# A change to a kernel

A Trainium2 kernel in raw Bass. Each change is traced through the code before it is run; then its result is given, and at the end why.

## The inputs

From the reference program:

~~~python
kernel_name = 'mk_adaln_d1_jaxref_r4_bd4b18'
~~~

The reference program's inputs, by name, type and shape:

~~~text
L0_attn_x: float32 [8, 1024, 256]
L0_attn_A: float32 [256, 256]
L0_attn_B: float32 [256, 256]
L0_attn_C: float32 [256, 256]
L0_attn_gamma: float32 [256]
L0_attn_beta: float32 [256]
L0_ffn_wf: float32 [256, 256]
L0_ffn_uf: float32 [256, 256]
L0_ffn_bf: float32 [256]
L0_ffn_wi: float32 [256, 256]
L0_ffn_ui: float32 [256, 256]
L0_ffn_bi: float32 [256]
L0_ffn_wc: float32 [256, 256]
L0_ffn_uc: float32 [256, 256]
L0_ffn_bc: float32 [256]
L0_ffn_wo: float32 [256, 256]
L0_ffn_uo: float32 [256, 256]
L0_ffn_bo: float32 [256]
L0_ffn_in_c: float32 [256]
L0_c: float32 [8, 256]
L0_wmod: float32 [256, 1536]
~~~

## The kernel

This version passes the check below. Parts that the changes do not touch are left out, as marked.

~~~python
import concourse.bass as bass
from concourse import mybir
from contextlib import ExitStack
class At:
    def __init__(self, i, c):
        self.i, self.c = i, c
    def lin(self, k, c0=0):
        c = k * self.c + c0
        return c if isinstance(self.i, int) else self.i * (2 * k) + c
    def half(self, k, back, c0=0):
        c = k * ((self.c - back) // 2) + c0
        return c if isinstance(self.i, int) else self.i * k + c
def adaln_kernel(nc, x, A, B, C, gamma, beta, wf, uf, bf, wi, ui, bi, wc, uc, bc, wo, uo, bo, in_c, cond, wmod, out):
    f32 = mybir.dt.float32
    f32r = mybir.dt.float32r
    i32 = mybir.dt.int32
    ALU = mybir.AluOpType
    ACT = mybir.ActivationFunctionType
    AX = mybir.AxisListType
    P = 128
    NB, S, D = x.shape
    K = P // NB
    L = S // K
    H = D // P
    SKIP = 18
    PAIRS = L // 2
    SP0 = SKIP // 2
    RP1 = PAIRS - SP0
    W = 2 * D
    EPS = 1e-5
    TOL = 2.0 ** -18
    R1LAG = 5
    UNITS1 = PAIRS + 4
    EARLY = ["B", "A", "C"]
    LATE = ["wf", "wi", "wc", "uf", "ui", "uc", "wo", "uo"]
    FIRST = ["cond", "ca", "x0", "sa", "B", "x1", "A", "x2", "wm1", "x3", "wm2", "x4", "C", "x5"]
    LOADS = {3: ["bias"], 4: ["x6"], 5: ["x7", "wf"], 6: ["wi"], 7: ["wc"], 8: ["uf"], 9: ["ui"], 10: ["uc"],
             11: ["wo"], 12: ["uo"], 26: ["tabs"]}
    PEELED = 18
    RAW = 12
    THREE = 8
    TB = 16
    NT = L // TB
    HT = TB // 2
    POS = TB * K
    ML = 8
    XL = 10
    OL = XL + 9
    NU = NT * NB
    AP = UNITS1 - RP1 - R1LAG
    U0 = AP - 1
    KEPT = RP1 + SP0 - AP
    LATE1 = {28: (0,), 32: (1,), 33: (2, 3), 34: (4, 5), 35: (6, 7)}
    CSEQ = [(0, 0, 0, 7), (0, 0, 2, 7), (0, 1, 0, 8), (0, 0, 4, 8), (0, 0, 6, 8), (0, 1, 2, 9), (0, 1, 4, 10), (0, 1, 6, 11)]
    CSEQ += [(T, j, 2 * q, 8 * T + 4 + 4 * j + q) for T in range(1, NT) for j in range(2) for q in range(4)]
    UNITS2 = NU + XL + 1
    NWX = 11
    LAST = NU - NB
    ON_POOL = (LAST, LAST + 2)
    HELD = NU - 4
    ON_DVE = (LAST + 1, LAST + 3, HELD, HELD + 1, HELD + 2)
    STORES = (LAST + 1, LAST + 3, HELD, LAST, HELD + 1, HELD + 2, LAST + 2)
    TANHS = (LAST + 1, LAST + 3, LAST, HELD, LAST + 2, HELD + 1, HELD + 2)
# ... lines 64 to 67 left out
    h_park = nc.dram_tensor("h_park", [L, P, D], f32, kind="Internal").ap()
    h_park_t = h_park.rearrange("t (b k) d -> b t k d", b=NB)
    rows_d = nc.dram_tensor("rows_d", [NB, 4, D], f32, kind="Internal").ap()
    ctx = ExitStack()
    with ctx:
        def sb(name, shape, dt=f32):
            return ctx.enter_context(nc.sbuf_tensor(name, shape, dt))
        def sem(name):
            return ctx.enter_context(nc.semaphore(name))
# ... lines 77 to 80 left out
        AT = sb("AT", [P, H, D])
        uoT = sb("uoT", [P, H, D])
        SPLIT = ["C", "wf", "wi", "wc", "uf", "ui", "uc", "wo"]
# ... lines 84 to 134 left out
        def htok(p):
            return hin[:, p % 3 if p < THREE else p % 2, :]
# ... lines 137 to 141 left out
        at = RAW * W
        raw = {n: state[:, at + i * W:at + (i + 1) * W].rearrange("p (m d) -> p m d", m=H) for i, n in enumerate(EARLY)}
        at += len(EARLY) * W
        for i, n in enumerate(LATE):
            raw[n] = wx[:, i, :].rearrange("p (m d) -> p m d", m=H)
        rows = wx[0:NB, len(LATE):len(LATE) + 2, :].rearrange("b i (j d) -> b (i j) d", j=2)
# ... lines 148 to 161 left out
        def bank(name):
            return ctx.enter_context(nc.psum_tensor(name, [P, 512], f32))
        psWR, psOF = (ctx.enter_context(nc.psum_tensor(n, [P, 2 * 512], f32)) for n in ("psWR", "psOF"))
# ... lines 165 to 167 left out
        BANK = {"B": psI, "A": psG, "C": psI}
        LBANK = (psG, psI)
# ... lines 170 to 262 left out
        s_U = sem("s_U")
        s_u = sem("s_u")
        s_W = sem("s_W")
        s_wx = sem("s_wx")
# ... lines 267 to 269 left out
        s_cl = sem("s_cl")
        s_Ul = sem("s_Ul")
        s_uz = sem("s_uz")
        s_up = sem("s_up")
        s_ub = sem("s_ub")
# ... lines 275 to 287 left out
        of_middle = [*s_x, *s_tA, *s_tW, *s_h, s_r, s_pre, s_tanh, s_hsh, s_hsl, s_skip, s_C, s_z, s_stA, s_mvA, s_veA, s_rA, s_ngA, s_nA,
                     s_zn, s_xg, s_zg, s_x1, s_stB, s_mvB, s_veB, s_rB, s_ngB, s_nB, s_xn, s_T, s_hi, s_lo, *s_gate,
                     s_f, s_i, s_g, s_fc, s_ig, s_c, s_chi, s_clo, k_diff, k_sum]
        of_end = [s_U, s_u, s_W, s_wx, s_ua, s_ot, s_ob, s_cl, s_Ul, s_uz, s_up, s_ub, s_oz, s_tL, s_fin, s_fp, *s_tG, k_flag, s_apart]
        r_over = sem("r_over")
        r_next = sem("r_next")
        def ranges(cuts, end):
            return list(zip(cuts, cuts[1:] + [end]))
        RUNS1 = ranges([*range(PEELED), *range(RP1, UNITS1)], UNITS1)
        def walk(eng, runs, unit):
            for a, b in runs:
                n = (b - a) // 2
                if n < 2:
                    n = 0
                if n:
                    with eng.Fori(0, n) as i:
                        unit(At(i, a), a)
                        unit(At(i, a + 1), a + 1)
                for c in range(a + 2 * n, b):
                    unit(At(0, c), c)
        def pair1(v, ref, back):
            return v.lin(1, SP0 - back) if ref - back < RP1 else v.lin(1, -RP1 - back)
        def has(ref, first, n):
            return first <= ref < first + n
        def tile1(ref):
            return xpre[ref - 2] if 2 <= ref < 6 else xin[:, ref % 2, :]
        def sums1(q):
            return ((psW, psR), (psO, psF))[q % 2]
        def row(p, off=0, n=W):
            return state[:, bass.ds(p * W + off, n)]
        def xb_of(t, m):
            return state[:, (t // 2) * W + m * D + (t % 2) * P:(t // 2) * W + m * D + (t % 2 + 1) * P]
        def pair_of(t, first):
            return t[:, :, :, first:first + 2, :].rearrange("p m b t k -> p m b (t k)")
        def by_chunk(t):
            return t.rearrange("p (b k) -> p b k", b=NB)
        def by_half(t):
            return t.rearrange("p (m b k) -> p m b k", m=H, b=NB)
        def tiles_of(n):
            b = n % NB
            return state[:, (n // NB) * HT * W:(n // NB + 1) * HT * W].rearrange("p (j b d) -> p j b d", j=2, b=NB)[:, :, b, :]
        def two(t):
            return t.rearrange("p (j d) -> p j d", j=2)
        def both(t):
            return t.rearrange("p (o d) -> p o d", o=1).broadcast_to([P, 2, D])
        def projected(T, j, b=None):
            return 1 + max(c for c, (t, i, first, _) in enumerate(CSEQ) if (t, i) == (T, j) and b in (None, first))
        def gb_of(o):
            i = o - LAST
            if i < 0:
                return tG[:, o % 2, :]
            return hin[:, i // 2, i % 2 * D:(i % 2 + 1) * D] if i < 6 else xin[:, 0, (i - 6) * D:(i - 5) * D]
        def sum_of(o):
            return wx[:, o % NWX, :] if o < HELD else (psC, psO, psW, psR)[o - HELD][:, :]
        def tanh_of(o):
            if o < LAST or o in ON_POOL:
                return wx[:, o % NWX, :]
            return {LAST + 1: psI, LAST + 3: psT}[o][:, :] if o < HELD else sum_of(o)
        def split_of(n, few, state_of):
            if n < NU - 2:
                return few[:, n % 2, :, :]
            i = (n - NU + 2) * H * POS
            return state_of[:, 0].rearrange("p m b t k -> p (m b t k)")[:, i:i + H * POS].rearrange("p (k n) -> p k n", k=H)
        def hi_at(n):
            return split_of(n, hi, hsh)
        def lo_at(n):
            return split_of(n, lo, hsl)
        def part_of(n, i, m):
            banks = ((psF, psF), (psI, psT), (psG, psR))[i] if n == NU - 1 else ((psF, psI, psG)[i],) * H
            return banks[m][:, m * POS:(m + 1) * POS]
        def n_pre(t):
            return 2 * (t - 2 * AP)
        def n_chi(n):
            return n - n // NB + 1
        def apart(eng):
            eng.sem_inc(s_apart, 1)
        def rounds(eng, body, name):
            left = eng.alloc_register("rounds_" + name)
            eng.reg_mov(left, K)
            with eng.Fori(0, left) as r:
                body()
                eng.wait_ge(k_flag, 1)
                eng.reg_mov(left, eng.value_load(again[0:1, 0:1], min_val=0, max_val=K))
                eng.drain().then_inc(r_over, 1)
                eng.wait_ge(r_next, r + 1)
        block = ctx.enter_context(nc.Block())
        @block.sync
        def _(sp):
# ... lines 376 to 404 left out
            def unit1(v, ref):
                if has(ref, 8, PAIRS - 8):
                    sp.wait_ge(a_tmp, v.lin(2, -2))
                    p = pair1(v, ref, 0)
                    sp.dma_start(xin[:, ref % 2, :], x_v[:, bass.ds(p * W, W)]).then_inc(a_x[ref % 2], 16)
                if has(ref, 2, PAIRS):
                    sp.wait_ge(a_h, v.lin(2, -2))
                    p = pair1(v, ref, 2)
                    sp.dma_start(h_park[bass.ds(p * 2, 2), :, :].rearrange("t p d -> p t d"),
                                 two(htok(ref - 2))).then_inc(a_park3[(ref - 2) % 3] if ref - 2 < THREE else a_park[ref % 2], 16)
                for what in LOADS.get(ref, []):
                    load(what)
            def clear(sems):
                for s in sems:
                    sp.sem_clear(s)
            def steps(n, j):
                first = (n // NB) * TB + j * HT
                return slice(first, first + HT)
            def load_h(c):
                T, j, b, _ = CSEQ[c]
                if c >= 3:
                    sp.wait_ge(s_z, c - 2)
                for i in range(2):
                    sp.dma_start(hin[:, c % 3, i * D:(i + 1) * D],
                                 h_park_t[b + i, T * TB + j * HT:T * TB + (j + 1) * HT, :, :]).then_inc(s_h[c % 3], 16)
            def load_x(m):
                if m >= 2:
                    sp.wait_ge(s_x1, m - 1)
                for j in range(2):
                    sp.dma_start(xin[:, m % 2, j * D:(j + 1) * D],
                                 x_t[m % NB, steps(m, j), :, :]).then_inc(s_x[m % 2], 16)
                sp.dma_start(tA[:, m % 2, :],
                             rows_d[m % NB:m % NB + 1, 0:2, :].rearrange("o i d -> o (i d)").broadcast_to([P, W])
                             ).then_inc(s_tA[m % 2], 16)
            def load_w(n):
                if n == 0:
                    sp.wait_ge(q_wobd, 16)
                if n >= 2:
                    sp.wait_ge(s_wx, n - 1)
                sp.dma_start(tW[:, n % 2, :], rows_d[n % NB:n % NB + 1, 3, :].broadcast_to([P, D])).then_inc(s_tW[n % 2], 16)
            def load_g(o):
                if o >= 2:
                    sp.wait_ge(s_ob, o - 1)
                sp.dma_start(tG[:, o % 2, :], rows_d[o % NB:o % NB + 1, 2, :].broadcast_to([P, D])).then_inc(s_tG[o % 2], 16)
            def load_last():
                sp.wait_ge(s_z, len(CSEQ))
                sp.wait_ge(s_x1, NU)
                for i in range(3):
                    sp.dma_start(two(hin[:, i, :]), rows_d[2 * i:2 * i + 2, 2, :].rearrange("(o b) d -> o b d", o=1)
                                 .broadcast_to([P, 2, D])).then_inc(s_tL, 16)
                sp.dma_start(two(xin[:, 0, :]), rows_d[6:8, 2, :].rearrange("(o b) d -> o b d", o=1)
                             .broadcast_to([P, 2, D])).then_inc(s_tL, 16)
            def store(o):
                if o < LAST:
                    sp.wait_ge(s_fin, o + 1)
                elif o in ON_POOL:
                    sp.wait_ge(s_fp, ON_POOL.index(o) + 1)
                else:
                    sp.wait_ge(s_fin, LAST + ON_DVE.index(o) + 1)
                for j in range(2):
                    sp.dma_start(out_t[o % NB, steps(o, j), :, :],
                                 tiles_of(o)[:, j, :]).then_inc(s_out, 16)
            def unit2(u):
                if u == U0:
# ... lines 469 to 474 left out
                    load_h(4)
                for c, (_, _, _, at) in enumerate(CSEQ):
                    if c >= 5 and at == u + 2:
                        load_h(c)
# ... lines 479 to 499 left out
            with sp.Fori(0, left) as r:
# ... lines 501 to 512 left out
                for o in STORES:
                    store(o)
                for j, done, n in ((0, s_fin, LAST + len(ON_DVE) + 1), (1, s_fp, len(ON_POOL) + 1)):
                    sp.wait_ge(done, n)
                    sp.dma_start(out_t[(NU - 1) % NB, steps(NU - 1, j), :, :], tiles_of(NU - 1)[:, j, :]).then_inc(s_out, 16)
# ... lines 518 to 525 left out
        def _(pool):
# ... lines 527 to 536 left out
            def unit1(v, ref):
                if has(ref, 1, PAIRS):
                    pool.wait_ge(a_mv, v.lin(2))
                    pool.tensor_tensor(ve[:, :], mv[:, :, 1], epst[:, :], ALU.add).then_inc(a_ve, 1)
                    pool.wait_ge(a_ve, v.lin(1))
                    pool.tensor_tensor(rstd[:, :], ve[:, :], mhalf[:, :], ALU.pow).then_inc(a_rstd, 1)
                    if ref == 1:
                        pool.wait_ge(q_tab, 2)
                    for tt in range(2):
                        pool.wait_ge(a_sc, v.lin(2, tt - 1))
                        h = htok(ref - 1)[:, tt * D:(tt + 1) * D]
                        pool.tensor_tensor(h, h, sa, ALU.add).then_inc(a_h, 1)
            def low(p):
                if p == AP:
                    pool.wait_ge(s_hsl, AP)
                pool.wait_ge(s_hsh, p + 1)
                j, t = p // 4 % 2, p % 4 * 2
                pool.tensor_tensor(pair_of(hsl[:, j], t), pair_of(hs, 2 * p % 4), pair_of(hsh[:, j], t).bitcast(f32),
                                   ALU.subtract).then_inc(s_hsl, 1)
            def xg_of(m):
                pool.wait_ge(s_x[m % 2], 32 * (m // 2 + 1))
                pool.wait_ge(s_tA[m % 2], 16 * (m // 2 + 1))
                xg = two(xin[:, m % 2, :])
                pool.tensor_tensor(xg, xg, both(tA[:, m % 2, D:W]), ALU.add).then_inc(s_xg, 1)
            def unit2(u):
                m, o = u - ML, u - OL
# ... lines 563 to 565 left out
                if norm:
                    pool.wait_ge(s_mvA, 2 * m + 2)
                    pool.tensor_tensor(veA[:, :], mvA[:, :, 1], epst[:, :], ALU.add).then_inc(s_veA, 1)
                    pool.wait_ge(s_veA, m + 1)
                    pool.wait_ge(s_zn, 2 * m)
# ... lines 571 to 592 left out
                if has(o + 1, 0, LAST):
# ... lines 594 to 597 left out
                    pool.wait_ge(s_wx, o + 2)
                    pool.wait_ge(s_u, (o + 1) // NB + 1)
                    t = wx[:, (o + 1) % NWX, :]
                    pool.tensor_tensor(t, t, uvec[:, :], ALU.add).then_inc(s_ua, 1)
                if norm:
                    pool.wait_ge(s_mvB, 2 * m + 2)
                    pool.tensor_tensor(veB[:, :], mvB[:, :, 1], epst[:, :], ALU.add).then_inc(s_veB, 1)
                    pool.wait_ge(s_veB, m + 1)
                    pool.wait_ge(s_xn, 2 * m)
# ... lines 607 to 612 left out
            def last_outputs():
                pool.wait_ge(s_u, NT + 1)
                for o in ON_POOL:
                    pool.tensor_tensor(sum_of(o), sum_of(o), uvec[:, :], ALU.add).then_inc(s_up, 1)
                pool.wait_ge(s_tL, 16 * 4)
                for i, o in enumerate(ON_POOL):
                    t = two(tanh_of(o))
                    pool.wait_ge(s_ot, LAST + TANHS.index(o) + 1)
                    pool.tensor_tensor(t, t, both(gb_of(o)), ALU.mult).then_inc(s_ob, 1)
                    pool.wait_ge(s_ob, LAST + i + 1)
                    pool.tensor_tensor(tiles_of(o), t, tiles_of(o), ALU.add).then_inc(s_fp, 1)
                t = wx[:, (NU - 1) % NWX, D:W]
                pool.wait_ge(s_ot, LAST + len(TANHS) + 1)
                pool.tensor_tensor(t, t, gb_of(NU - 1), ALU.mult).then_inc(s_ob, 1)
                pool.wait_ge(s_ob, LAST + len(ON_POOL) + 1)
                pool.tensor_tensor(tiles_of(NU - 1)[:, 1, :], t, tiles_of(NU - 1)[:, 1, :], ALU.add).then_inc(s_fp, 1)
            def body():
                walk(pool, RUNS1, unit1)
                for u in range(U0, UNITS2):
                    unit2(u)
                last_outputs()
            rounds(pool, body, "pool")
        @block.scalar
        def _(act):
# ... lines 637 to 639 left out
            def weight(name):
                act.wait_ge(q_wT, EARLY.index(name) + 1)
                src = BANK[name][:, :].rearrange("p (k d) -> p k d", k=H)
                dst = whi[name] if name in whi else AT
                act.activation(dst[:, :, :], src, ACT.Copy).then_inc(q_whi, 1)
            def late(i):
                act.wait_ge(q_lT, i + 1)
                dst = whi[LATE[i]] if LATE[i] in whi else uoT
                act.activation(dst[:, :, :], LBANK[i % 2][:, :].rearrange("p (k d) -> p k d", k=H), ACT.Copy).then_inc(q_lhi, 1)
            def prepare():
                act.wait_ge(q_cond, 16)
                act.activation(csig, cn, ACT.Sigmoid).then_inc(q_sig, 1)
            def tanhs(v, tt):
                for m in range(H):
                    act.wait_ge(a_r, v.lin(4, -4 * R1LAG + 2 * tt + m + 1))
                    act.activation(hs[:, m, :, tt, :], by_chunk(sums1(v.c - R1LAG)[m][:, tt * P:(tt + 1) * P]), ACT.Tanh).then_inc(a_tanh, 1)
            def starts():
                for m in range(H):
                    act.activation(hs[:, m, :, 3, 1:K], by_chunk(sums1(RP1 - 1)[m][:, P:2 * P])[:, :, 0:K - 1], ACT.Tanh).then_inc(a_start, 1)
# ... lines 659 to 704 left out
            def summed(t):
                if t == 1:
                    act.wait_ge(a_end, 3)
                if t >= 4:
                    act.wait_ge(s_hsl, (t - 4) // 2 + 1)
                for m in range(H):
                    act.wait_ge(s_r, 2 * t + m + 1)
                    act.activation(hs[:, m, :, t % 4, :], by_chunk(sums1(RP1 + t // 2)[m][:, t % 2 * P:(t % 2 + 1) * P]), ACT.Tanh).then_inc(s_tanh, 1)
            def step(t):
                act.wait_ge(s_hsl, (t - 4) // 2 + 1)
                if t < 2 * XL:
                    for m in range(H):
                        act.wait_ge(s_pre, n_pre(t) + m + 1)
                        act.activation(hs[:, m, :, t % 4, :], by_chunk(pre[:, m * P:(m + 1) * P]), ACT.Tanh).then_inc(s_tanh, 1)
                else:
                    act.wait_ge(s_pre, n_pre(t) + 2)
                    act.activation(hs[:, :, :, t % 4, :], by_half(pre[:, :]), ACT.Tanh).then_inc(s_tanh, H)
            def high(p):
                act.wait_ge(s_tanh, 4 * p + 4)
                if p >= 8:
                    act.wait_ge(s_C, projected(p // 8 - 1, p // 4 % 2))
                j, t = p // 4 % 2, p % 4 * 2
                act.activation(pair_of(hsh[:, j], t), pair_of(hs, 2 * p % 4), ACT.Copy).then_inc(s_hsh, 1)
            def normal(dst, m, nm, rstd, done):
                for j in range(2):
                    act.activation(dst[:, j * D:(j + 1) * D], tiles_of(m)[:, j, :], ACT.Identity, bias=nm[:, j:j + 1],
                                   scale=rstd[:, j:j + 1]).then_inc(done, 1)
            def xn_of(m):
                act.wait_ge(s_nB, m + 1)
                act.wait_ge(s_T, m)
                normal(xn2, m, nmB, rstdB, s_xn)
            def ngA_of(m):
                act.wait_ge(s_mvA, 2 * m + 2)
                act.wait_ge(s_nA, m)
                act.activation(ngA[:, :], mvA[:, :, 0], ACT.Copy, scale=-1.0).then_inc(s_ngA, 1)
            def ng_of(m):
                act.wait_ge(s_mvB, 2 * m + 2)
                act.wait_ge(s_nB, m)
                act.activation(ngB[:, :], mvB[:, :, 0], ACT.Copy, scale=-1.0).then_inc(s_ngB, 1)
            def hi_of(n):
                act.wait_ge(s_T, n + 1)
                if n == 0:
                    act.wait_ge(q_cb, 2)
                if n >= NU - 2:
                    act.wait_ge(s_C, len(CSEQ))
                elif n >= 2:
                    act.wait_ge(s_W, n - 1)
                for k in range(H):
                    act.activation(hi_at(n)[:, k, :], psT[:, k * POS:(k + 1) * POS], ACT.Copy,
                                   scale=cb1T[:, k, n % NB:n % NB + 1]).then_inc(s_hi, 1)
            def gate(n, i):
                dst, src, fn, done = ((psF[:, :], psF, ACT.Sigmoid, s_f), (psI[:, :], psI, ACT.Sigmoid, s_i),
                                      (gg[:, :, :].rearrange("p m n -> p (m n)"), psG, ACT.Tanh, s_g))[i]
                act.wait_ge(s_gate[i], n + 1)
                for m in range(H):
                    act.activation(dst[:, m * POS:(m + 1) * POS], src[:, m * POS:(m + 1) * POS], fn,
                                   bias=biasT[:, i, m, n % NB:n % NB + 1]).then_inc(done, 1)
            def tanh_wx(o):
                act.wait_ge(s_ua, o + 1)
                act.activation(wx[:, o % NWX, :], wx[:, o % NWX, :], ACT.Tanh).then_inc(s_ot, 1)
            def last_gate(i, m):
                n, t = NU - 1, part_of(NU - 1, i, m)
                act.wait_ge(s_gate[i], n + 1 + m)
                act.activation(t if i == 1 else gg[:, m, :], t, ACT.Sigmoid if i == 1 else ACT.Tanh,
                               bias=biasT[:, i, m, n % NB:n % NB + 1]).then_inc(s_i if i == 1 else s_g, 1)
            def unit2(u):
                rec = has(u, AP, PAIRS - AP)
                m, n, o = u - ML, u - XL, u - OL
                if u == ML + 1:
                    ng_of(0)
                if rec:
                    step(2 * u)
                if n == 0:
                    act.wait_ge(q_bias0, 1)
                    gate(n, 0)
                if u == ML + 1:
                    xn_of(0)
                    high(ML)
                    ngA_of(1)
                if u == ML + 2:
                    ngA_of(2)
                if has(m - 1, 1, NU - 1):
                    xn_of(m - 1)
                if has(n - 1, 0, NU) and (n - 1) % NB < NB - 1:
                    act.wait_ge(s_c, n)
                    act.activation(chi[:, :, :], cst[:, :, :], ACT.Copy).then_inc(s_chi, 1)
                if has(o, 0, LAST - 1):
                    tanh_wx(o)
                if u == ML + 1:
                    step(2 * u + 1)
                    hi_of(0)
                if u == ML + 2:
                    step(2 * u + 1)
                if has(m, 0, NU):
                    if m not in (1, 2):
                        ngA_of(m)
                    act.wait_ge(s_nA, m + 1)
                    act.wait_ge(s_x1, m)
                    normal(zn, m, nmA, rstdA, s_zn)
                if rec and u not in (ML + 1, ML + 2):
                    step(2 * u + 1)
                if u == ML:
                    for i, src in enumerate((psW[0:NB, :], psI[0:NB, 0:D])):
                        act.wait_ge(q_gb, 3 + i)
                        act.activation(shr[:, 2 * i:2 * i + 2 - i, :], src.rearrange("b (i d) -> b i d", d=D), ACT.Copy).then_inc(q_shr, 1)
                if has(n + 1, 1, NU - 1):
                    hi_of(n + 1)
                if rec and u != ML:
                    high(u)
                if has(n, NB, LAST) and n % NB == 0:
                    g = n // NB - 1
                    act.wait_ge(s_U, g + 1)
                    act.wait_ge(s_ua, NB * g)
                    act.activation(uvec[:, :], psO[:, :], ACT.Copy).then_inc(s_u, 1)
                if has(n, 0, NU):
                    if n > 0:
                        act.wait_ge(s_c, n)
                        gate(n, 0)
                    if n < NU - 1:
                        gate(n, 1)
                        gate(n, 2)
                    else:
                        last_gate(1, 0)
                        tanh_wx(LAST - 1)
                        last_gate(2, 0)
                        last_gate(1, 1)
                        last_gate(2, 1)
                if has(m, 1, NU - 1):
                    ng_of(m)
            def last_outputs():
                act.wait_ge(s_ua, LAST)
                for j, src in enumerate((psF, psG)):
                    act.wait_ge(s_Ul, j + 1)
                    act.activation(uvec[:, j * D:(j + 1) * D], src[:, 0:D], ACT.Copy).then_inc(s_u, 1)
                for i, o in enumerate(TANHS):
                    if o in ON_POOL:
                        act.wait_ge(s_up, ON_POOL.index(o) + 1)
                    elif o < HELD:
                        act.wait_ge(s_uz, ON_DVE.index(o) + 1)
                    else:
                        act.wait_ge(s_ub, o - HELD + 1)
                    act.activation(tanh_of(o), tanh_of(o), ACT.Tanh).then_inc(s_ot, 1)
                act.wait_ge(s_ub, 4)
                act.activation(wx[:, (NU - 1) % NWX, D:W], psR[:, D:W], ACT.Tanh).then_inc(s_ot, 1)
                act.activation(psR[:, 0:D], psR[:, 0:D], ACT.Tanh).then_inc(s_ot, 1)
                act.wait_ge(s_fin, LAST + 1)
                for s in of_middle[0:len(of_middle) // 2]:
                    act.sem_clear(s)
            def body():
                prepare()
                walk(act, RUNS1, unit1)
                for u in range(U0, UNITS2):
                    unit2(u)
                last_outputs()
            rounds(act, body, "act")
        @block.vector
        def _(dve):
            dve.wait_ge(q_ident, 7)
            def halfw(t, tt):
                return t[:, tt * D:(tt + 1) * D]
            def prepare():
                dve.wait_ge(q_sig, 1)
                dve.tensor_tensor(csig, cn, csig, ALU.mult).then_inc(q_silu, 1)
                dve.wait_ge(q_scTp, 1)
                dve.tensor_copy(scE, psR[:, 0:H * NB].rearrange("p (k b o) -> p k b o", k=H, o=1)
                                .broadcast_to([P, H, NB, K])).then_inc(q_scT, 1)
                dve.tensor_copy(scT, psR[:, 0:H * NB].rearrange("p (k b) -> p k b", k=H)).then_inc(q_scT, 1)
                dve.wait_ge(a_x[0], 16)
                for tt in range(2):
                    dve.bn_stats(st[:, tt, :], halfw(xin[:, 0, :], tt)).then_inc(a_stats, 1)
                dve.wait_ge(a_stats, 2)
                apart(dve)
                for tt in range(2):
                    dve.bn_aggr(mv[:, tt, :], st[:, tt, :]).then_inc(a_mv, 1)
                dve.wait_ge(q_mod, 1)
                dve.tensor_scalar(ca1, psC[:, D:W], 1.0, None, ALU.add).then_inc(q_tab, 1)
                dve.wait_ge(q_tab, 1)
            def weight_low(i, name):
                dve.wait_ge(q_whi, EARLY.index(name) + 1)
                dve.tensor_tensor(wlo[name][:, :, :], BANK[name][:, :].rearrange("p (k d) -> p k d", k=H),
                                  whi[name][:, :, :].bitcast(f32), ALU.subtract).then_inc(q_wlo, 1)
            def split_tables():
                dve.wait_ge(q_bias, 16 * 7)
                dve.wait_ge(q_cb, 2)
                dve.tensor_copy(c0z[:, :, 0], c0[:, :]).then_inc(q_sbc, 1)
                dve.tensor_copy(sbT_hi[:, :, :], sbT[:, :, :]).then_inc(q_sbc, 1)
                dve.wait_ge(q_sbc, 1)
                dve.tensor_copy(c0z_hi[:, :, :], c0z[:, :, :]).then_inc(q_sbc, 1)
                dve.wait_ge(q_sbc, 2)
                dve.tensor_tensor(sbT_lo[:, :, :], sbT[:, :, :], sbT_hi[:, :, :].bitcast(f32), ALU.subtract).then_inc(q_sbc, 1)
                dve.wait_ge(q_sbc, 3)
                dve.tensor_tensor(c0z_lo[:, :, :], c0z[:, :, :], c0z_hi[:, :, :].bitcast(f32), ALU.subtract).then_inc(q_sbc, 1)
            def tables(i):
                g = i % 2
                given, sign, size = mods[:, 3 * g, :], signs[:, g, :], sizes[:, g, :]
                if i == 0:
                    dve.wait_ge(q_col, 2)
                elif i == 8:
                    dve.wait_ge(q_bias, 16 * 7)
                if i >= 2:
                    dve.wait_ge(q_colt, min(i - 1, 7))
                if i < 2:
                    dve.tensor_scalar(sign, given, 0.0, 2.0, ALU.is_ge, ALU.mult).then_inc(q_colt, 1)
                elif i < 4:
                    dve.scalar_tensor_tensor(size, sign, -1.0, given, ALU.add, ALU.mult).then_inc(q_colt, 1)
                elif i < 6:
                    dve.tensor_scalar(size, size, 0.25, None, ALU.max).then_inc(q_colt, 1)
                elif i < 8:
                    dve.scalar_tensor_tensor((size, rows[:, 2, :])[g], sign, -1.0, size, ALU.add, ALU.mult).then_inc(q_colt, 1)
                else:
                    dve.tensor_tensor(rows[:, g, :], sizes[:, 0, :], (gamma_b, beta_b)[g], ALU.mult).then_inc(q_colt, 1)
            def late(i):
                if LATE[i] not in wlo:
                    return
                dve.wait_ge(q_lhi, i + 1)
                dve.tensor_tensor(wlo[LATE[i]][:, :, :], LBANK[i % 2][:, :].rearrange("p (k d) -> p k d", k=H),
                                  whi[LATE[i]][:, :, :].bitcast(f32), ALU.subtract).then_inc(q_llo, 1)
            def unit1(v, ref):
# ... lines 923 to 925 left out
                def count(tt):
                    if has(ref, 1, PAIRS - 1):
                        if tt == 0:
                            if 2 <= ref < 6:
                                dve.wait_ge(a_xp[ref - 2], 16)
                            else:
                                dve.wait_ge(a_x[ref % 2], v.half(16, 0, 16 if ref < 2 else -16))
                            dve.wait_ge(a_mv, v.lin(2))
                            apart(dve)
                        dve.bn_stats(st[:, tt, :], halfw(tile1(ref), tt)).then_inc(a_stats, 1)
# ... lines 936 to 945 left out
                if norm:
# ... lines 947 to 954 left out
                    elif pair >= THREE:
                        dve.wait_ge(a_park[(ref - 1) % 2], v.half(16, 1, -8 * THREE))
                    for tt in range(2):
                        dve.wait_ge(a_mv, v.lin(2, tt - 1))
# ... lines 959 to 980 left out
                if ref == 9:
                    dve.wait_ge(q_rowT, 1)
                    dve.tensor_scalar(cb1T[:, :, :], psG[:, 0:H * NB].rearrange("p (m b) -> p m b", m=H), 1.0, None, ALU.add).then_inc(q_cb, 1)
                    dve.tensor_copy(sbT[:, :, :], psG[:, H * NB:2 * H * NB].rearrange("p (m b) -> p m b", m=H)).then_inc(q_cb, 1)
            def low(p):
                dve.wait_ge(s_hsh, p + 1)
                j, t = p // 4 % 2, p % 4 * 2
                dve.tensor_tensor(pair_of(hsl[:, j], t), pair_of(hs, 2 * p % 4), pair_of(hsh[:, j], t).bitcast(f32),
                                  ALU.subtract).then_inc(s_hsl, 1)
            def boundary():
                dve.wait_ge(a_tanh, 4 * RP1)
                dve.tensor_copy(by_half(h_end[:, :]), hs[:, :, :, 1, :]).then_inc(a_end, 1)
            def step(t):
                xb = state[:, (t // 2) * W:(t // 2 + 1) * W].rearrange("p (m t n) -> p m t n", m=H, t=2)[:, :, t % 2, :]
                if t < 2 * XL:
                    for m in range(H):
                        dve.wait_ge(s_r, 2 * t + m + 1)
                        dve.tensor_tensor(pre[:, m * P:(m + 1) * P], (psR, psF)[m][:, 0:P], xb[:, m, :], ALU.add).then_inc(s_pre, 1)
                else:
                    dve.wait_ge(s_r, 2 * t + 2)
                    dve.tensor_tensor(pre[:, :].rearrange("p (m n) -> p m n", m=H),
                                      psR[:, 0:D].rearrange("p (m n) -> p m n", m=H), xb, ALU.add).then_inc(s_pre, H)
            def z_of(c):
                T, j, b, _ = CSEQ[c]
                dve.wait_ge(s_C, c + 1)
                dve.wait_ge(s_h[c % 3], 32 * (c // 3 + 1))
                z = state[:, T * HT * W + (j * NB + b) * D:T * HT * W + (j * NB + b + 2) * D]
                dve.tensor_tensor(z, (psC, psO)[c % 2][:, :], hin[:, c % 3, :], ALU.add).then_inc(s_z, 1)
            def z_stats(c):
                T, j, b, _ = CSEQ[c]
                z = state[:, T * HT * W + (j * NB + b) * D:T * HT * W + (j * NB + b + 2) * D]
                dve.wait_ge(s_z, c + 1)
                apart(dve)
                for i in range(2):
                    dve.bn_stats(stA[:, T % 2, 2 * (b + i) + j, :], halfw(z, i)).then_inc(s_stA, 1)
            def projected_tiles(c):
                z_of(c)
                z_stats(c)
            def mean_var(m):
                dve.wait_ge(s_stA, 2 * max(projected(m // NB, j, m % NB // 2 * 2) for j in range(2)))
                dve.wait_ge(s_nA, m)
                apart(dve)
                for j in range(2):
                    dve.bn_aggr(mvA[:, j, :], stA[:, m // NB % 2, 2 * (m % NB) + j, :]).then_inc(s_mvA, 1)
            def row_stats(m):
                dve.wait_ge(s_x1, m + 1)
                apart(dve)
                for j in range(2):
                    dve.bn_stats(stB[:, j, :], tiles_of(m)[:, j, :]).then_inc(s_stB, 1)
                dve.wait_ge(s_stB, 2 * m + 2)
                dve.wait_ge(s_nB, m)
                apart(dve)
                for j in range(2):
                    dve.bn_aggr(mvB[:, j, :], stB[:, j, :]).then_inc(s_mvB, 1)
            def kept_part(n):
                dve.wait_ge(s_f, 2 * n + 2)
                prev = cst[:, :, :]
                if n % NB == 0:
                    prev = c0[:, :].rearrange("p (m o) -> p m o", o=1).broadcast_to([P, H, POS])
                dve.tensor_tensor(gf[:, :, :], psF[:, :].rearrange("p (m n) -> p m n", m=H), prev, ALU.mult).then_inc(s_fc, 1)
            def summed_x(n):
                dve.wait_ge(s_W, n + 1)
                dve.wait_ge(s_tW[n % 2], 16 * (n // 2 + 1))
                dve.tensor_tensor(two(sum_of(n)), two(psW[:, :]), both(tW[:, n % 2, :]), ALU.add).then_inc(s_wx, 1)
            def scaled_rows(m):
                dve.wait_ge(s_zg, m + 1)
                dve.tensor_tensor(tiles_of(m), two(zn[:, :]), two(xin[:, m % 2, :]), ALU.add).then_inc(s_x1, 1)
            def unit2(u):
                rec = has(u, AP, PAIRS - AP)
# ... lines 1050 to 1060 left out
                elif has(n - 1, 0, NU):
# ... lines 1062 to 1069 left out
                    else:
                        dve.wait_ge(s_chi, n_chi(n - 2))
                    dve.tensor_tensor(cst[:, :, :], i2, gf[:, :, :], ALU.add).then_inc(s_c, 1)
                    if u <= PAIRS:
                        summed_x(n - 1)
# ... lines 1075 to 1099 left out
                if u == PAIRS + 7:
                    dve.wait_ge(k_sum, 1)
                    dve.tensor_scalar(miss[:, :], psR[0:1, 0:1], P * D - 0.5, float(K), ALU.is_lt, ALU.mult).then_inc(k_diff, 1)
                    dve.wait_ge(k_diff, 5)
                    dve.tensor_copy(again[:, :], miss[:, :]).then_inc(k_flag, 1)
                if rec and u != ML + 1:
                    step(2 * u + 1)
                if u == ML - 1:
                    projected_tiles(here[1])
                if u == SP0:
                    dve.wait_ge(s_tanh, 4 * SP0)
                    dve.tensor_copy(by_half(h_skip[:, :]), hs[:, :, :, (SKIP - 1) % 4, :]).then_inc(s_skip, 1)
                if u == ML:
                    scaled_rows(0)
                    row_stats(0)
                    step(2 * u + 2)
                    projected_tiles(here[2])
                if u == ML + 1:
                    dve.wait_ge(q_gb, 1)
                    dve.tensor_tensor(rows[:, 3, :], psG[0:NB, 0:D], bo_b, ALU.add).then_inc(q_wobr, 1)
                if has(n + 1, 0, NU):
                    dve.wait_ge(s_hi, 2 * n + 4)
                    for k in range(H):
                        dve.scalar_tensor_tensor(lo_at(n + 1)[:, k, :], psT[:, k * POS:(k + 1) * POS],
                                                 cb1T[:, k, (n + 1) % NB:(n + 1) % NB + 1],
                                                 hi_at(n + 1)[:, k, :].bitcast(f32), ALU.mult, ALU.subtract).then_inc(s_lo, 1)
                if u == XL - 1:
                    dve.wait_ge(q_shc, 1)
                    dve.tensor_tensor(biasT[:, :, :, :], psI[:, D:D + 3 * H * NB].rearrange("p (n m b) -> p n m b", n=3, m=H),
                                      bias[:, :, :].rearrange("p n (m o) -> p n m o", o=1).broadcast_to([P, 3, H, NB]),
                                      ALU.add).then_inc(q_bias0, 1)
                if u == XL - 1:
                    step(2 * u + 2)
                if n == 0:
                    kept_part(n)
                if has(m, 1, NU - 1):
                    scaled_rows(m)
                if has(m, 1, NU - 1) and not rec:
                    kept_part(n)
                    row_stats(m)
                if has(o, 0, LAST):
                    dve.wait_ge(s_ob, o + 1)
                    dve.tensor_tensor(tiles_of(o), two(wx[:, o % NWX, :]), tiles_of(o), ALU.add).then_inc(s_fin, 1)
                if has(m, 1, NU - 1) and rec:
                    row_stats(m)
                if has(n, 0, NU):
                    if n > 0 and (rec or m >= NU):
                        kept_part(n)
                    if n < HELD and not rec:
                        summed_x(n)
                    elif HELD <= n < NU - 1:
                        if n == HELD:
                            dve.wait_ge(s_z, len(CSEQ))
                        elif n == HELD + 1:
                            dve.wait_ge(s_u, NT - 1)
                        else:
                            dve.wait_ge(s_wx, HELD)
                        dve.wait_ge(s_tW[n % 2], 16 * (n // 2 + 1))
                        dve.tensor_copy(two(sum_of(n)), both(tW[:, n % 2, :])).then_inc(s_wx, 1)
            def last_state():
                for m in range(H):
                    dve.wait_ge(s_i, 2 * NU - 1 + m)
                    dve.wait_ge(s_g, 2 * NU - 1 + m)
                    i2 = part_of(NU - 1, 1, m)
                    dve.tensor_tensor(i2, i2, gg[:, m, :], ALU.mult).then_inc(s_ig, 1)
                    dve.wait_ge(s_fc, NU)
                    dve.wait_ge(s_ig, NU + m)
                    dve.wait_ge(s_chi, n_chi(NU - 2))
                    dve.tensor_tensor(cst[:, m, :], i2, gf[:, m, :], ALU.add).then_inc(s_cl, 1)
            def last_outputs():
                for o in ON_DVE[0:2]:
                    for j, u in enumerate((psF, psG)):
                        dve.wait_ge(s_u, NT + j)
                        half = slice(j * D, (j + 1) * D)
                        last = dve.tensor_tensor(tanh_of(o)[:, half], u[:, 0:D], sum_of(o)[:, half], ALU.add)
                    last.then_inc(s_uz, 1)
                dve.wait_ge(s_tL, 16 * 4)
                for i, o in enumerate(ON_DVE):
                    t = two(tanh_of(o))
                    dve.wait_ge(s_ot, LAST + TANHS.index(o) + 1)
                    dve.tensor_tensor(t, t, both(gb_of(o)), ALU.mult).then_inc(s_oz, 1)
                    dve.wait_ge(s_oz, i + 1)
                    dve.tensor_tensor(tiles_of(o), t, tiles_of(o), ALU.add).then_inc(s_fin, 1)
                t = psR[:, 0:D]
                dve.wait_ge(s_ot, LAST + len(TANHS) + 2)
                dve.tensor_tensor(t, t, gb_of(NU - 1), ALU.mult).then_inc(s_oz, 1)
                dve.wait_ge(s_oz, len(ON_DVE) + 1)
                dve.tensor_tensor(tiles_of(NU - 1)[:, 0, :], t, tiles_of(NU - 1)[:, 0, :], ALU.add).then_inc(s_fin, 1)
            def body():
                prepare()
                dve.tensor_copy(hs[:, :, :, 1, :], by_half(h_skip[:, :])).then_inc(a_end, 1)
                dve.memset(hs[:, :, :, 3, 0:1], 0.0).then_inc(a_end, 1)
                walk(dve, RUNS1, unit1)
                low(AP - 1)
                dve.wait_ge(a_xb, KEPT)
                for u in range(U0, UNITS2):
                    unit2(u)
                last_outputs()
            rounds(dve, body, "dve")
        @block.tensor
        def _(pe):
            pe.wait_ge(q_ident, 7)
            def busy():
                for _ in range(2):
                    pe.matmul(psT[:, 0:D], scE[:, 0, :, :].rearrange("p b n -> p (b n)"), wm[0][:, 0, 0:D], start=True, stop=True)
            def table(what, ps, first):
                pe.wait_ge(q_wm[what], 16)
                for k in range(H):
                    last = pe.matmul(ps, scE[:, k, :, :].rearrange("p b n -> p (b n)"), wm[0][:, k, first:first + D],
                                     start=(k == 0), stop=(k == H - 1))
                last.then_inc(q_mod, 1)
            def batch_rows(j):
                pe.wait_ge(q_wm[f"wm{j}"], 16)
                pe.wait_ge(q_scT, 2)
                for k in range(H):
                    last = pe.matmul((psF, psO)[j - 1][0:NB, :], scT[:, k, :], wm[j][:, k, :], start=(k == 0), stop=(k == H - 1))
                last.then_inc(q_mod, 1)
            def batch_columns():
                pe.wait_ge(q_col, 2)
                pe.wait_ge(q_whi, 2)
                for i in range(2):
                    for m in range(H):
                        at = (i * H + m) * NB
                        last = pe.transpose(psG[:, at:at + NB], mods[:, 2 - i, m * P:(m + 1) * P], ident[0:NB, 0:NB])
                last.then_inc(q_rowT, 1)
            def transposes(bank, name):
                pe.wait_ge(q_w[name], 16)
                for k in range(H):
                    for m in range(H):
                        ins = pe.transpose(bank[:, k * D + m * P:k * D + (m + 1) * P],
                                           raw[name][:, m, k * P:(k + 1) * P], ident[:, :])
                return ins
            def weight(name):
                if name == "C":
                    pe.wait_ge(q_whi, 1)
                    pe.wait_ge(q_wlo, 1)
                transposes(BANK[name], name).then_inc(q_wT, 1)
            def late(i):
                if i == 0:
                    pe.wait_ge(q_cb, 2)
                elif i == 1:
                    pe.wait_ge(q_whi, len(EARLY))
                    pe.wait_ge(q_wlo, 2)
                else:
                    pe.wait_ge(q_lhi, i - 1)
                    pe.wait_ge(q_llo, i - 1)
                transposes(LBANK[i % 2], LATE[i]).then_inc(q_lT, 1)
            def prepare():
                pe.wait_ge(q_silu, 1)
                for k in range(H):
                    last = pe.transpose(psR[:, k * NB:(k + 1) * NB], csig[:, k * P:(k + 1) * P], ident[0:NB, 0:NB])
                last.then_inc(q_scTp, 1)
                pe.wait_ge(q_scT, 1)
                table("ca", psC[:, D:W], D)
                table("sa", psO[:, 0:D], 0)
                weight("B")
                busy()
                weight("A")
            def recur1(v, tt, first):
                if tt == 0:
                    pe.wait_ge(a_xb, v.lin(1, 1 - R1LAG))
                for m in range(H):
                    for k in range(H):
                        if m == 0 and not first:
                            pe.wait_ge(a_tanh, v.lin(4, -4 * R1LAG + 2 * tt - 1 + k))
                        ins = pe.matmul(sums1(v.c - R1LAG)[m][:, tt * P:(tt + 1) * P], AT[:, k, m * P:(m + 1) * P],
                                        hs[:, k, :, 1 - tt, :], start=False, stop=(k == H - 1), skip_group_check=True)
                    ins.then_inc(a_r, 1)
# ... lines 1268 to 1326 left out
            def summed(t):
                for m in range(H):
                    for k in range(H):
                        if m == 0 and t == 0:
                            pe.wait_ge(a_start, 1 + k)
                        elif m == 0:
                            pe.wait_ge(s_tanh, 2 * t - 1 + k)
                        ins = pe.matmul(sums1(RP1 + t // 2)[m][:, t % 2 * P:(t % 2 + 1) * P], AT[:, k, m * P:(m + 1) * P],
                                        hs[:, k, :, (t - 1) % 4, :], start=False, stop=(k == H - 1), skip_group_check=True)
                    ins.then_inc(s_r, 1)
# ... lines 1337 to 1353 left out
            def project(c, first=0, end=2):
# ... lines 1355 to 1362 left out
                if c % 2 and c >= 15:
                    pe.wait_ge(s_u, (c - 15) // 8 + 1)
                for i in range(first, end):
                    n = 0
# ... lines 1367 to 1375 left out
            def split3(parts, name, xhi, xlo, starts, stop, low, only=None):
                for m in range(H) if only is None else (only,):
                    n = 0
                    for k in range(H):
                        for w, xx in ((whi, xhi), (whi, xlo), (wlo, xhi)):
                            n += 1
                            if n == 2 and m == 0:
                                pe.wait_ge(*low)
                            last = pe.matmul(parts[m], w[name][:, k, m * P:(m + 1) * P], xx[:, k, :],
                                             start=(n == 1 and m <= starts), stop=(stop and n == 3 * H and m == H - 1),
                                             skip_group_check=True)
                return last
# ... lines 1388 to 1404 left out
            def gate_c(n, i, only=None):
                if i == 0:
                    pe.wait_ge(s_chi, n_chi(n - 1))
                split3([part_of(n, i, m) for m in range(H)], ("uf", "ui", "uc")[i], chi[:, :, :], clo[:, :, :], -1, True,
                       (s_clo, n_chi(n - 1)), only).then_inc(s_gate[i], 1)
            def tokens(m):
                pe.wait_ge(s_xn, 2 * m + 2)
                if m > 0:
                    pe.wait_ge(s_hi, 2 * m)
                    pe.wait_ge(s_lo, 2 * m)
                for k in range(H):
                    for j in range(2):
                        last = pe.transpose(psT[:, k * POS + j * P:k * POS + (j + 1) * P],
                                            xn2[:, j * D + k * P:j * D + (k + 1) * P], ident[:, :])
                last.then_inc(s_T, 1)
            def times_wo(n):
# ... lines 1421 to 1424 left out
                else:
                    if n < NU - 1:
                        pe.wait_ge(s_wx, n + 1)
                    ps = sum_of(n)
                for j in range(2):
                    c = 0
# ... lines 1431 to 1438 left out
            def times_uo(g):
                pe.wait_ge(s_c, NB * (g + 1))
                pe.wait_ge(s_z, min(8 * g + 14, 8 * NT))
                for j in range(2):
                    for k in range(H):
                        last = pe.matmul(psO[:, j * D:(j + 1) * D], cst[:, k, j * P:(j + 1) * P], uoT[:, k, :],
                                         start=(k == 0 and j == 0), stop=(k == H - 1), skip_group_check=True)
                last.then_inc(s_U, 1)
            def shift_wo():
                pe.wait_ge(q_lhi, len(LATE))
                pe.wait_ge(q_llo, len(LATE) - 1)
                pe.wait_ge(q_sbc, 5)
                n = 0
                for k in range(H):
                    for s, w in ((sbT_hi, whi), (sbT_hi, wlo), (sbT_lo, whi)):
                        n += 1
                        last = pe.matmul(psG[0:NB, 0:D], s[:, k, :], w["wo"][:, k, :], start=(n == 1), stop=(n == 3 * H))
                last.then_inc(q_gb, 1)
            def shift_row(i):
                ps = (psW[0:NB, 0:D], psW[0:NB, D:W], psI[0:NB, 0:D])[i]
                n = 0
                for name, shi, slo in ((("wf", "wi", "wc")[i], sbT_hi, sbT_lo), (("uf", "ui", "uc")[i], c0z_hi, c0z_lo)):
                    for k in range(H):
                        for w, few in ((whi, shi), (whi, slo), (wlo, shi)):
                            n += 1
                            last = pe.matmul(ps, few[:, k, :], w[name][:, k, :], start=(n == 1), stop=(n == 12))
                last.then_inc(q_gb, 1)
            def shift_columns():
                pe.wait_ge(q_shr, 2)
                for i in range(3):
                    for m in range(H):
                        at = D + (i * H + m) * NB
                        last = pe.transpose(psI[:, at:at + NB], shr[:, i, m * P:(m + 1) * P], ident[0:NB, 0:NB])
                last.then_inc(q_shc, 1)
# ... lines 1473 to 1536 left out
            def add_u(o):
                for j in range(2):
                    if o == HELD:
                        pe.wait_ge(s_u, NT + j)
                    last = pe.matmul(sum_of(o)[:, j * D:(j + 1) * D], ident[:, :], uvec[:, j * D:(j + 1) * D],
                                     start=False, stop=True, skip_group_check=True)
                last.then_inc(s_ub, 1)
            def last_outputs():
                for k in range(H):
                    pe.wait_ge(s_cl, k + 1)
                    for j, dst in enumerate((psF, psG)):
                        last = pe.matmul(dst[:, 0:D], cst[:, k, j * P:(j + 1) * P], uoT[:, k, :],
                                         start=(k == 0), stop=(k == H - 1), skip_group_check=True)
                        if k == H - 1:
                            last.then_inc(s_Ul, 1)
                times_wo(HELD)
                add_u(HELD)
                times_wo(HELD + 1)
                add_u(HELD + 1)
                times_wo(HELD + 2)
                add_u(HELD + 2)
                for j in range(2):
                    pe.matmul(psR[:, j * D:(j + 1) * D], ident[:, :], tW[:, (NU - 1) % 2, :], start=(j == 0), stop=False,
                              skip_group_check=True)
                times_wo(NU - 1)
                add_u(NU - 1)
            def body():
                prepare()
                walk(pe, RUNS1, unit1)
                for u in range(U0, UNITS2):
                    unit2(u)
                last_outputs()
            rounds(pe, body, "pe")
_INS = ["L0_attn_x", "L0_attn_A", "L0_attn_B", "L0_attn_C", "L0_attn_gamma", "L0_attn_beta",
        "L0_ffn_wf", "L0_ffn_uf", "L0_ffn_bf", "L0_ffn_wi", "L0_ffn_ui", "L0_ffn_bi", "L0_ffn_wc", "L0_ffn_uc",
        "L0_ffn_bc", "L0_ffn_wo", "L0_ffn_uo", "L0_ffn_bo", "L0_ffn_in_c", "L0_c", "L0_wmod"]
def kernel(**inputs):
# ... lines 1574 to 1579 left out
    for name in _INS:
        a = _np.ascontiguousarray(inputs[name])
        arrays[f"in_{name}_dram"] = a
        args.append(nc.dram_tensor(f"in_{name}_dram", a.shape, _mybir.dt.from_np(a.dtype), kind="ExternalInput").ap())
    shape = inputs["L0_attn_x"].shape
    args.append(nc.dram_tensor("out_0_dram", shape, _mybir.dt.float32, kind="ExternalOutput").ap())
# ... lines 1586 to 1589 left out
~~~

## The check

Each version is built for the chip and then run in the instruction-level simulator with its race detector on. The run must end, and the outputs must be finite and agree with the reference within bounds. A version can fail by a data race, a semaphore race, a deadlock, NaN or inf, wrong values, a read of memory that it has not written, or a refusal by the build. The simulator fills memory that was never written with NaN and refuses most reads of bytes that still belong to an earlier tile.

## Change 1, to the kernel above

~~~diff
--- before.py
+++ after.py
@@ -1169,7 +1169,7 @@
             def last_outputs():
                 for o in ON_DVE[0:2]:
                     for j, u in enumerate((psF, psG)):
-                        dve.wait_ge(s_u, NT + j)
+                        dve.wait_ge(s_Ul, j + 1)
                         half = slice(j * D, (j + 1) * D)
                         last = dve.tensor_tensor(tanh_of(o)[:, half], u[:, 0:D], sum_of(o)[:, half], ALU.add)
                     last.then_inc(s_uz, 1)
~~~

### Trace

1. One hunk, in DVE `last_outputs`. In the loop over `ON_DVE[0:2]` and over `(psF, psG)`, `dve.wait_ge(s_u, NT + j)` becomes `dve.wait_ge(s_Ul, j + 1)`. It touches the semaphores `s_u` (ACT) and `s_Ul` (PE), reads `psF[:, 0:D]` and `psG[:, 0:D]`, reads two `wx` slots, and writes `psI` and `psT`. Shapes are unchanged.

2. What did the old values mean? `s_u` is incremented in ACT `unit2` under `has(n, NB, LAST) and n % NB == 0`. `has(ref, first, n)` covers `first <= ref < first + n`, so n runs from NB to NB + LAST - 1 = NU - 1. The multiples of NB there are NB, 2NB, ..., (NT-1)NB, which gives NT - 1 increments. ACT `last_outputs` then adds one after copying psF (value NT) and one after copying psG (NT + 1). The old wait `NT + j` therefore meant that ACT had finished reading that very bank into `uvec`.

3. What do the new values mean? PE `last_outputs` increments `s_Ul` at `k == H - 1`: first on the psF matmul, then on the psG one. Value 1 means psF is complete and value 2 means psG is complete. TensorE matmuls complete in program order by the Trainium skill's tensor engine page. The read-after-write on both banks stays covered.

4. Is the DVE write into `tanh_of(LAST + 1)` = psI and `tanh_of(LAST + 3)` = psT still safe? The last gate's `part_of(NU - 1, 1, m)` lives in psI for m=0 and psT for m=1. ACT finishes these in `last_gate(1, m)` and increments `s_i`. DVE `last_state` waits `s_i`, multiplies in place, and its add reads `i2` and increments `s_cl`. PE waits `s_cl` 1 and 2 before either `s_Ul` increment, so `s_Ul >= 1` carries both halves' completion. This closes.

5. Are the `wx` slots written? `sum_of(LAST + 1)` and `sum_of(LAST + 3)` come from `summed_x`, which increments `s_wx`. At n = NU - 2 DVE runs `dve.wait_ge(s_wx, HELD)`, and with o up to HELD - 1 both slots are covered. Pool's last additions of `uvec` use LAST and LAST + 2, other slots. The printed lines close this.

6. Could the change deadlock or race on the semaphore? DVE issues `last_state`'s `s_cl` before this wait, PE needs only `s_cl` for `s_Ul`, and PE is the only printed source of its two increments. ACT still waits `s_Ul` too, and waiting does not consume a value. `s_Ul` sits in `of_end`; the lines that clear that list are left out, and nothing printed clears it early. No hang follows.

7. What now orders ACT's read of psF against DVE's read? ACT: `act.wait_ge(s_Ul, j + 1)` then `act.activation(uvec[:, j * D:(j + 1) * D], src[:, 0:D], ACT.Copy)`. DVE: `dve.wait_ge(s_Ul, j + 1)` then `tensor_tensor(tanh_of(o)[:, half], u[:, 0:D], sum_of(o)[:, half], ALU.add)`. With j=0 both are released by the same PE increment; ACT also waits `s_ua >= LAST`, which adds no edge to or from DVE. Neither engine signals the other between release and read.

8. Does read against read matter? The Trainium skill's PSUM page says two engines on one bank and 32-partition quadrant at once raise a collision, ScalarE read with VectorE read included, and that colliding readers mostly get wrong data. Both here read all 128 partitions and the same 256 columns of psF, so all four quadrants overlap. The case is the same for j=1 on psG, and for the second `o`, whose waits at 1 and 2 are already met.

9. Does some later edge still separate them? ACT's first tanh waits `s_uz`, which comes after the DVE reads, but ACT's copies precede it in ACT's queue. That orders the tanh and leaves the copies unordered with DVE. The removed `s_u` wait was the only edge from the copy to DVE's read.

10. Weighing: data availability, the psI and psT reuse, and progress all hold. The fault is the unordered ACT and DVE access to banks psF and psG, released by one increment and likely to overlap in time. The forecast is a PSUM bank conflict, reported as a data race; the remaining doubt is whether the detector counts two reads.

Verdict before the run: it fails with a data race (chance of passing: 23 in 100).

### Result

The version failed with a data race.

~~~text
PsumBankConflict: PSUM bank conflict (core 0): Activation READ(psOF) and the earlier DVE READ(psOF) both use PSUM bank 3, partitions 0-31, and nothing orders them: the earlier instruction is DVE instruction #893 and engine Activation is only synchronized with DVE instructions through #891.
Prior Instruction I-6002 : DVE TensorTensor wait:S[s_Ul]>=1 out=[dt.float32@psI_set:[[512, 128], [1, 256]]] in=[dt.float32@psOF_set+512:[[1024, 128], [1, 256]], dt.float32@wx_set+1536:[[5632, 128], [1, 256]]] op=AluOpType.add 
Current Instruction I-3873 : ACT Activation wait:S[s_Ul]>=1 out=[dt.float32@uvec_set:[[512, 128], [1, 256]]] in=[dt.float32@psOF_set+512:[[1024, 128], [1, 256]], 0, 1, 0] func=ActivationFunctionType.Copy  update:S[s_u]++1
~~~

## Trying a fix

Steps 7 to 9 found this fault. DVE #893, I-6002, is the first `psF` add, and ACT I-3873 is the `psF` copy into `uvec`; both wait `s_Ul >= 1` in bank 3. The repair keeps DVE's early release and holds ACT's copies until `s_uz` is 2.

~~~diff
--- before.py
+++ after.py
@@ -834,4 +834,5 @@
             def last_outputs():
                 act.wait_ge(s_ua, LAST)
+                act.wait_ge(s_uz, 2)
                 for j, src in enumerate((psF, psG)):
                     act.wait_ge(s_Ul, j + 1)
~~~

The second `s_uz` increment follows all four DVE adds, so both banks are read by DVE before ACT copies either. Those adds need `s_Ul`, which needs `s_cl` from `last_state`; none of them needs the final `s_u` counts, so no printed cycle appears. ACT's later `s_uz` waits are already met. The remaining risk is a left-out line that clears `s_Ul` or relied on the removed `s_u` edge, which looks small. Chance of passing: 90 in 100.

The patched version passed the check.

The patched version passed in the simulator, not on a chip. Waiting for `s_uz` at 2 puts DVE's reads of both banks before ACT's copies, so it cures the fault and leaves DVE's add free of ACT's copy. It gives up overlap: ACT's `psF` copy also waits for DVE's last `psG` read. The run does not test what step 8 says of reads on a chip.

## Why change 1 failed

Two engines on one PSUM bank and quadrant need an edge between them, ScalarE read with VectorE read included; the Trainium skill's PSUM page says so. Before the change, `dve.wait_ge(s_u, NT + j)` held each DVE read until ACT's copy from that bank had completed. That page measured an error status and mostly wrong data, so a chip would be expected to show both where the reads overlap.

The trace in hindsight. The forecast was right. Steps 7 and 8 decided it, with step 9's conclusion about the copies.

Step 9 is partly false: "ACT's first tanh waits `s_uz`, which comes after the DVE reads". In the failing version that wait is `s_uz >= 1`, which follows only the two reads of o = LAST + 1; the reads of LAST + 3 precede value 2. Step 7 is also too strong in saying that ACT's wait on `s_ua` "adds no edge to or from DVE": Pool increments `s_ua` after `pool.wait_ge(s_wx, o + 2)`, and DVE increments `s_wx`, so the wait does carry an edge from earlier DVE work. That edge reaches none of the reads in `last_outputs`, so the finding is unchanged.

The result settles the doubt in step 10: the detector does report two reads. The psG pair and the second pass from step 8 were not reported; in the patched version the one wait stands ahead of both copies and so covers them too. Step 6 touched left-out clearing lines without resting the finding on them.

To carry over. When a wait on a reader's completion is replaced by a wait on the producer's, check whether another engine accesses the same PSUM bank and quadrant with no other edge between the two accesses; two reads by different engines in one bank and quadrant need an edge too.
